# A change to a kernel

A Trainium2 kernel in raw Bass. Each change is traced through the code before it is run; then its result is given, and at the end why.

## The inputs

From the reference program:

~~~python
kernel_name = 'mk_gnn_ffn_d1_gnn_r8_481e9d'
~~~

The reference program's inputs, by name, type and shape:

~~~text
x: float32 [12500, 256]
src: int32 [200000]
dst: int32 [200000]
edge_weight: float32 [200000]
L0_gnn_W1: float32 [256, 256]
L0_gnn_b1: float32 [256]
L0_gnn_W2: float32 [256, 256]
L0_gnn_b2: float32 [256]
L0_ffn_W1: float32 [256, 1024]
L0_ffn_b1: float32 [1024]
L0_ffn_Wg: float32 [1024, 8]
L0_ffn_bg: float32 [8]
L0_ffn_Wd: float32 [8, 1024, 256]
L0_ffn_bd: float32 [8, 256]
~~~

## The kernel

This version passes the check below. Parts that the changes do not touch are left out, as marked.

~~~python
import concourse.bass as bass
from concourse import mybir
from contextlib import ExitStack
P = 128
def bass_gnn_then_routed_ffn(
    nc: bass.Bass,
    x: bass.AP,
    src: bass.AP,
    dst: bass.AP,
    edge_weight: bass.AP,
    gnn_W1: bass.AP,
    gnn_b1: bass.AP,
    gnn_W2: bass.AP,
    gnn_b2: bass.AP,
    ffn_W1: bass.AP,
    ffn_b1: bass.AP,
    ffn_Wg: bass.AP,
    ffn_bg: bass.AP,
    ffn_Wd: bass.AP,
    ffn_bd: bass.AP,
    out: bass.AP,
):
    f32, i32 = mybir.dt.float32, mybir.dt.int32
    ALU, ACT, AX = mybir.AluOpType, mybir.ActivationFunctionType, mybir.AxisListType
    N, C = x.shape
    E = dst.shape[0]
    HID = ffn_W1.shape[1]
    NX = ffn_Wg.shape[1]
    KC = C // P
    KH = HID // P
    T = 4
    GE = T * P
    W = 96
    SLOTS = 8
    HALF = SLOTS // 2
    ITERS = -(-E // (GE * SLOTS))
    NG = ITERS * SLOTS
    NH = NG // HALF
    NB = -(-N // P)
    LAST = N - (NB - 1) * P
    NPAD = NB * P
    DEPTH = 5
    AGG = NPAD + W
    GCH = -(-NG // P)
    TBL = NG + 8
    FULL_ROWS = E // GE
    LAST_EDGES = E - FULL_ROWS * GE
    BODY = (GCH - 1) * P
    TAILG = NG - BODY
    NT = NB + NX - 1
    QB = 4
    RING = 2 * QB
    LB = 7
    PAY = HID + C
    FAR = float(NT * P)
    EPS = 1e-5
    PACK = 14
    KWIN = (N - 1) // W
    LNC = NB // T
    LNI = LNC // SLOTS
    LTAIL = NB - LNC * T
    assert SLOTS == 2 * HALF and HALF == 4 and NB < 256 and NPAD < (1 << PACK)
    assert NB % (2 * LB) == 0 and 0 < TAILG <= 32 and FULL_ROWS > BODY
    assert LNC == LNI * SLOTS and LTAIL == 2 and NT % RING == 1 and NH < P
    xn_d = nc.dram_tensor("xn_scratch", [N, C], f32, kind="Internal").ap()
    h1_d = nc.dram_tensor("h1_scratch", [NPAD, C], f32, kind="Internal").ap()
    pay_d = nc.dram_tensor("pay_scratch", [NPAD, PAY], f32, kind="Internal").ap()
    gtab_d = nc.dram_tensor("group_scratch", [2, GCH * P], i32, kind="Internal").ap()
    ctx = ExitStack()
    with ctx:
        def sb(name, shape, dt=f32):
            return ctx.enter_context(nc.sbuf_tensor(name, shape, dt))
        def ps(name, shape):
            return ctx.enter_context(nc.psum_tensor(name, shape, f32))
        def sem(name):
            return ctx.enter_context(nc.semaphore(name))
# ... lines 77 to 82 left out
        S = sb("S", [P, 2, T, W])
        Sov = sb("Sov", [P, T, W])
        cur = sb("cur", [P, T])
        woff = sb("woff", [P, KWIN + 1])
        regs = sb("regs", [1, NH, 4], i32)
        wins = sb("wins", [1, NG, 2], i32)
        wg1 = sb("wg1", [P, KC, C])
        wg2 = sb("wg2", [P, KC, C])
        w1 = sb("w1", [P, KC, HID])
        wgate = sb("wgate", [P, KH, NX])
        b1col = sb("b1col", [P, KH])
        brow = sb("brow", [P, 2 * C + NX])
        zb = sb("zb", [P, C])
        ident = sb("ident", [P, P])
        ones = sb("ones", [P, P])
        before = sb("before", [P, P])
# ... lines 99 to 106 left out
        zneg = sb("zneg", [P, C])
        zexp = sb("zexp", [P, C])
        work = sb("work", [P, 16 * C])
        HT = work[:, 0:HID].rearrange("p (k n) -> p k n", k=KH)
        hid = work[:, HID:2 * HID].rearrange("p (k n) -> p k n", k=KH)
        payh = work[:, 2 * HID:3 * HID]
        w0 = 3 * HID
        xnT = work[:, w0:w0 + C].rearrange("p (k n) -> p k n", k=KC)
        xn2, x1, xb = (work[:, w0 + C * n:w0 + C * (n + 1)] for n in (1, 2, 3))
        helu, hout = payh[:, 0:C], payh[:, C:2 * C]
        eneg = sb("eneg", [P, C])
        esum = sb("esum", [P, C])
        bstat = sb("bstat", [P, 6])
        bmv = sb("bmv", [P, 2])
        bstd = sb("bstd", [P, 2])
        LG = sb("LG", [P, NB + DEPTH, NX])
        epsc = sb("epsc", [P, 1])
        prefer = sb("prefer", [P, NX])
        tnum = sb("tnum", [P, NT])
        iota_p = sb("iota_p", [P, P])
        node = sb("node", [P, NB])
        lists = sb("lists", [P, 2, NT])
# ... lines 129 to 131 left out
        RW = GCH * GE
        def table(n, dt=f32):
            v = flat[:, n * RW:(n + 1) * RW]
            return (v if dt is f32 else v.bitcast(dt)).rearrange("p (c e) -> p c e", c=GCH)
        rdst_i, rsrc_i, rwgt, rdst, rsrc, rrel = table(0, i32), table(1, i32), table(2), table(3), table(4), table(5)
        def gvec(n, dt=f32):
            v = flat[:, 6 * RW + n * GCH:6 * RW + (n + 1) * GCH]
            return v if dt is f32 else v.bitcast(dt)
        def grow(n, dt=f32):
            v = work[0:1, n * GCH * P:(n + 1) * GCH * P]
            return v if dt is f32 else v.bitcast(dt)
        rflat = rows[:, :, :, :].rearrange("p s t c -> p (s t c)")
        def gate(n):
            return rflat[:, n * NB * NX:(n + 1) * NB * NX].rearrange("p (b e) -> p b e", e=NX)
        def per_node(n):
            return rflat[:, 7 * NB * NX + n * NB:7 * NB * NX + (n + 1) * NB]
        wdk = flat[:, 0:NX * KH * C].rearrange("p (k xc) -> p k xc", k=KH)
        o1 = NX * KH * C
        bd = flat[:, o1:o1 + NX * C]
        o2 = o1 + NX * C
        obuf = flat[:, o2:o2 + QB * C].rearrange("p (b c) -> p b c", b=QB)
        payx = flat[:, o2 + QB * C:o2 + QB * C + QB * PAY].rearrange("p (b f) -> p b f", b=QB)
        o3 = o2 + QB * C
        lane_is = flat[:, o3:o3 + 2 * LB * P].rearrange("p (s b n) -> p s b n", s=2, b=LB)
        o4 = o3 + 2 * LB * P
        tile_is = flat[:, o4:o4 + 4 * LB * NT].rearrange("p (s b v n) -> p s b v n", s=2, b=LB, v=2)
        HTx = work[:, 0:2 * HID].rearrange("p (b k n) -> p b k n", b=2, k=KH)
        assert max(o3 + QB * PAY, o4 + 4 * LB * NT) <= KC * AGG and 6 * RW + 8 * GCH <= KC * AGG
        assert 8 * GCH * P <= 16 * C and 7 * NB * NX + 16 * NB <= SLOTS * T * C
        pA = ps("pA", [P, 2, 512])
        pZ = ps("pZ", [P, 512])
        pT = ps("pT", [P, 512])
        pB = ps("pB", [P, 1024])
        pC = ps("pC", [P, 1024])
        pOV = pZ[:, C:C + KC * W]
        pL = pT[:, 0:2 * NT]
        pLG = pA[:, 1, KC * W:KC * W + NX]
        block = ctx.enter_context(nc.Block())
        s_held = {e.engine: sem(f"held_{n}") for n, e in
                  (("sync", nc.sync), ("pool", nc.gpsimd), ("dve", nc.vector), ("act", nc.scalar))}
        s_const = sem("constants_ready")
        NCONST = 10
        s_rows_clear = sem("edge_rows_padded")
        s_rows = sem("edge_rows_loaded")
        s_w = sem("weights_loaded")
        s_tchain = sem("dve_table_step")
        s_float = sem("edge_rows_float")
        s_tT = sem("table_transposed")
# ... lines 180 to 210 left out
        s_elu = [sem(f"elu_ready_{l}") for l in range(2)]
        s_free = [sem(f"elu_store_done_{l}") for l in range(2)]
        s_eln = [sem(f"elu_step_{l}") for l in range(2)]
# ... lines 214 to 220 left out
        s_xT = sem("block_transposed")
        s_xTc = sem("block_transpose_copied")
        s_hT = sem("hidden_ready")
        s_hb = sem("hidden_biased")
        s_gelu = sem("hidden_activated")
        s_log = sem("logits_ready")
        s_lg = sem("logits_copied")
        s_hback = sem("hidden_transposed_back")
        s_payc = sem("hidden_rows_copied")
        s_payst = sem("hidden_rows_stored")
        s_payfree = sem("hidden_rows_store_done")
        s_gate = sem("dve_gate_step")
        s_dlog = sem("logits_less_max_ready")
        s_gexp = sem("gate_exp_ready")
        s_oh = sem("choice_ready")
        s_rank = sem("ranks_ready")
        s_tile = sem("place_matrices_ready")
        s_lmm = sem("list_products_done")
        s_wd = sem("expert_weights_loaded")
        s_et = sem("dve_expert_table_step")
        s_etr = sem("expert_table_ready")
        s_ids = sem("ids_staged")
        s_pg = [sem(f"payload_gathered_{i}") for i in range(QB)]
        s_eT = sem("expert_tile_transposed")
# ... lines 245 to 249 left out
        s_out = [sem(f"output_scattered_{i}") for i in range(QB)]
        def need(eng, semaphore, value):
            if isinstance(value, int) and value < 1:
                return
            eng.wait_ge(semaphore, value)
        def hold(eng, semaphore, value):
            if isinstance(value, int) and value < 1:
                return
            eng.wait_ge(semaphore, value)
            if not isinstance(value, int):
                eng.sem_inc(s_held[eng.engine], 1)
        class Steps:
            def __init__(self, eng, semaphore):
                self.eng, self.sem, self.base, self.n = eng, semaphore, 0, 0
            def then(self, ins, own=False):
                self.n += 1
                ins.then_inc(self.sem, 1)
                (hold if own else need)(self.eng, self.sem, self.base + self.n)
        def within(value, low, high):
            return nc.s_assert_within(value, low, high, skip_runtime_bounds_check_because=
                                      "windows end at the group's largest dst, which is below the number of nodes")
        def runs(eng, count):
            yield 0
            with eng.Fori(1, count - 1) as i:
                yield i
            yield count - 1
        def flows(k, j):
            return not isinstance(j, int) or j - k < NB
        def half_flags(eng, h):
            v = eng.value_load(regs[0:1, bass.ds(h, 1), 0], min_val=0, max_val=(1 << 17) - 1)
            return v >> 16, (v >> 8) & 255, v & 255
        def overflow_windows(eng, g):
            ws = eng.value_load(wins[0:1, bass.ds(g, 1), 0], min_val=0, max_val=NG * P)
            we = eng.value_load(wins[0:1, bass.ds(g, 1), 1], min_val=0, max_val=NG * P)
            return ws, we
        def ticks(eng, start, end, tick):
            with eng.If(start < end):
                with eng.Fori(start, end) as j:
                    tick(nc.s_assert_within(j, 0, NB - 1, skip_runtime_bounds_check_because=
                                            "the table's last end is the number of blocks"))
        @block.sync
        def _(sp):
            def x_chunk(c):
                return x[bass.ds(c * (T * P), T * P), :].rearrange("(t p) f -> p t f", p=P)
            def xn_chunk(c):
                return xn_d[bass.ds(c * (T * P), T * P), :].rearrange("(t p) f -> p t f", p=P)
            AHEAD = SLOTS - 2
# ... lines 297 to 299 left out
            for to, frm in ((rdst_i, dst), (rsrc_i, src), (rwgt, edge_weight)):
                sp.dma_start(to[:, 0:GCH - 1, :],
                             frm[0:BODY * GE].rearrange("(c p e) -> p c e", p=P, e=GE)).then_inc(s_rows, 16)
                sp.dma_start(to[0:FULL_ROWS - BODY, GCH - 1, :],
                             frm[BODY * GE:FULL_ROWS * GE].rearrange("(p e) -> p e", e=GE)).then_inc(s_rows, 16)
                sp.dma_start(to[FULL_ROWS - BODY:FULL_ROWS - BODY + 1, GCH - 1, 0:LAST_EDGES],
                             frm[FULL_ROWS * GE:E].rearrange("(a e) -> a e", a=1)).then_inc(s_rows, 16)
            for c in range(2, AHEAD):
                sp.dma_start(rows[:, c, :, :], x_chunk(c)).then_inc(s_xin[c], 16)
            for i in runs(sp, LNI):
                for s in range(SLOTS):
                    c = SLOTS * i + s
                    to = (s + AHEAD) % SLOTS
                    if not isinstance(i, int) or c + AHEAD <= LNC:
                        need(sp, s_xst[to], 16 * (i + 1 if s >= 2 else i))
                        if isinstance(i, int) and c + AHEAD == LNC:
                            sp.dma_start(rows[:, to, 0, :], x[LNC * T * P:(NB - 1) * P, :]).then_inc(s_xin[to], 16)
                            sp.dma_start(rows[0:LAST, to, 1, :], x[(NB - 1) * P:N, :]).then_inc(s_xin[to], 16)
                        else:
                            sp.dma_start(rows[:, to, :, :], x_chunk(c + AHEAD)).then_inc(s_xin[to], 16)
                    sp.wait_ge(s_nd, c + 1)
                    sp.wait_ge(s_na, c + 1)
                    sp.wait_ge(s_np, c + 1)
                    sp.dma_start(xn_chunk(c), rows[:, s, :, :]).then_inc(s_xst[s], 16)
            sp.wait_ge(s_nd, LNC + 1)
            sp.wait_ge(s_na, LNC + 1)
            sp.dma_start(xn_d[LNC * T * P:(NB - 1) * P, :], rows[:, 0, 0, :]).then_inc(s_xst[0], 16)
            sp.dma_start(xn_d[(NB - 1) * P:N, :], rows[0:LAST, 0, 1, :]).then_inc(s_xst[0], 16)
            for to, frm in ((wg1, gnn_W1), (wg2, gnn_W2), (w1, ffn_W1), (wgate, ffn_Wg)):
                sp.dma_start(to[:, :, :], frm.rearrange("(k p) n -> p k n", p=P)).then_inc(s_w, 16)
            for at, frm in ((0, gnn_b1), (C, gnn_b2), (2 * C, ffn_bg)):
                n = frm.shape[0]
                sp.dma_start(brow[:, at:at + n], frm.rearrange("(a n) -> a n", a=1).to_broadcast([P, n]))\
                  .then_inc(s_w, 16)
            with nc.allow_non_contiguous_dma(reason="1024 bias values, once"):
                sp.dma_start(b1col[:, :], ffn_b1.rearrange("(k p) -> p k", p=P)).then_inc(s_w, 16)
            sp.sem_inc(s_free[0], 1)
            sp.wait_ge(s_elu[0], 2)
            sp.sem_inc(s_free[0], 1)
            with sp.Fori(0, NB) as b:
                sp.wait_ge(s_elu[0], b + 3)
                sp.dma_start(h1_d[bass.ds(b * P, P), :], hout).then_inc(s_h1st, 16)
                sp.wait_ge(s_h1st, 16 * (b + 1))
                sp.sem_inc(s_free[0], 1)
            sp.sem_inc(s_free[1], 1)
            sp.sem_inc(s_payfree, 1)
            sp.wait_ge(s_elu[1], 1)
            sp.dma_start(xb, x[0:P, :]).then_inc(s_xb, 16)
            def blocks_io(j, load=None, x1_rows=True, hidden_rows=True):
                if x1_rows or load is not None:
                    sp.wait_ge(s_elu[1], j + 2)
                if load is not None:
                    load()
                if x1_rows:
                    sp.dma_start(pay_d[bass.ds((j - 1) * P, P), HID:PAY], x1).then_inc(s_x1st, 16)
                    sp.wait_ge(s_x1st, 16 * j)
                sp.sem_inc(s_free[1], 1)
                sp.wait_ge(s_payc, j + 2)
                if hidden_rows:
                    b = j - DEPTH
                    sp.dma_start(pay_d[bass.ds(b * P, P), 0:HID], payh).then_inc(s_payst, 16)
                    sp.wait_ge(s_payst, 16 * (b + 1))
                sp.sem_inc(s_payfree, 1)
            def load_x(j):
                sp.dma_start(xb, x[bass.ds(j * P, P), :]).then_inc(s_xb, 16)
# ... lines 365 to 380 left out
        def _(pool):
# ... lines 382 to 399 left out
            with nc.allow_non_contiguous_dma(reason="512 values each, once"):
                pool.dma_start(gtab_d[0, :].rearrange("(c p) -> p c", p=P), gvec(7, i32)).then_inc(s_gst, 16)
                pool.dma_start(gtab_d[1, :].rearrange("(c p) -> p c", p=P), gvec(4, i32)).then_inc(s_gst, 16)
            pool.wait_ge(s_gst, 32)
            pool.dma_start(grow(0, i32), gtab_d[0:1, :]).then_inc(s_gld, 16)
            pool.dma_start(grow(1, i32), gtab_d[1:2, :]).then_inc(s_gld, 16)
            for i in runs(pool, LNI):
                for s in range(SLOTS):
                    c = SLOTS * i + s
                    hold(pool, s_nmr, c + 1)
                    pool.tensor_scalar(rows[:, s, T - 1, :], rows[:, s, T - 1, :], mv[:, s % 2, T - 1, 0:1],
                                       rstd[:, s % 2, T - 1:T], ALU.subtract, ALU.mult).then_inc(s_np, 1)
                if isinstance(i, int) and i == 0:
                    pool.wait_ge(s_tcopied, 3 * GCH)
# ... lines 414 to 428 left out
                        hold(pool, s_mm[layer], g + 1)
                        for t in range(T):
                            at = idx[:, s // HALF, s % HALF, t:t + 1]
                            pool.indirect_dma_start(rows[:, s, t, :], None, source,
                                                    bass.IndirectOffsetOnAxis(at, 0))\
                                .then_inc(s_gath[layer][s], 16)
            pool.wait_ge(s_payst, 16 * NB)
            pool.wait_ge(s_x1st, 16 * NB)
            def gather(t, q, r):
                hold(pool, s_ids, t + 1)
                pool.indirect_dma_start(payx[:, q, :], None, pay_d,
                                        bass.IndirectOffsetOnAxis(ids[:, r:r + 1], 0)).then_inc(s_pg[q], 16)
            def scatter(t, q, r):
                hold(pool, s_o, t + 3)
                pool.indirect_dma_start(out, bass.IndirectOffsetOnAxis(ids[:, r:r + 1], 0), obuf[:, q, :],
                                        None, bounds_check=N - 1, oob_is_err=False).then_inc(s_out[q], 16)
            for q in range(QB):
                gather(q, q, q)
# ... lines 447 to 454 left out
        def _(act):
            for n in range(3 * GCH):
# ... lines 457 to 459 left out
                act.activation((tdst, tsrc, twgt)[n // GCH][:, :, c * P:c * P + cnt],
                               pB[:, (n % 2) * 512:(n % 2 + 1) * 512].rearrange("p (t g) -> p t g", t=T)[:, :, 0:cnt],
                               ACT.Copy).then_inc(s_tcopied, 1)
            def root(c, par, n):
                act.wait_ge(s_var, c + 1)
                act.activation(std[:, par, 0:n], mv[:, par, 0:n, 1], ACT.Sqrt, bias=epsc[:, :]).then_inc(s_std, 1)
            def normalise(c, slot, par, n):
                act.wait_ge(s_nmr, c + 1)
                for t in range(1, max(n - 1, 2)):
                    last = act.activation(rows[:, slot, t, :], rows[:, slot, t, :], ACT.Identity,
                                          bias=nmr[:, par, t:t + 1], scale=rstd[:, par, t:t + 1])
                last.then_inc(s_na, 1)
# ... lines 472 to 481 left out
            act.wait_ge(s_regs, 1)
            act.wait_ge(s_const, NCONST)
            def stage_block(layer, j, h):
                act.wait_ge(s_add[layer], HALF * (h + 1) + 2)
                hold(act, s_z[layer], j + 1)
                act.activation(stage[:, :, :], aggT[:, :, bass.ds(j * P, P)], ACT.Copy).then_inc(s_stage[layer], 1)
            def exponent(layer, j):
                act.wait_ge(s_zb[layer], j + 2)
                act.wait_ge(s_elu[layer], j + 1)
                act.activation(zneg[:, :], zb[:, :], ACT.Relu, scale=-1.0).then_inc(s_zneg[layer], 1)
                act.wait_ge(s_zneg[layer], j + 1)
                act.activation(zexp[:, :], zneg[:, :], ACT.Exp, scale=-1.0).then_inc(s_zexp[layer], 1)
            def tick1(j, h):
                if flows(0, j):
                    stage_block(0, j, h)
                exponent(0, j)
                if flows(0, j):
                    hold(act, s_stage[0], j + 2)
                    act.activation(aggT[:, :, bass.ds(j * P, P)], zeros[:, :, :], ACT.Copy).then_inc(s_blkclear, 1)
            def tick2(j, h):
                if flows(0, j):
# ... lines 503 to 505 left out
                if flows(2, j):
                    act.wait_ge(s_var2, j + 1)
                    act.wait_ge(s_xn2, j + 1)
                    act.activation(bstd[:, 0:1], bmv[:, 1:2], ACT.Sqrt, bias=epsc[:, :]).then_inc(s_std2, 1)
                act.wait_ge(s_hback, j + 2)
                act.wait_ge(s_payfree, j + 1)
                act.activation(payh, pC[:, :], ACT.Copy).then_inc(s_payc, 1)
                if flows(4, j):
                    act.wait_ge(s_hb, j + 2)
                    act.wait_ge(s_log, j + 2)
                    act.activation(HT, hid, ACT.Gelu).then_inc(s_gelu, 1)
            for sm in (s_stage[0], s_zexp[0], s_stage[1], s_zexp[1], s_std2, s_gelu, s_payc):
                act.sem_inc(sm, 1)
# ... lines 519 to 530 left out
            def copy_half(t, b2):
                act.wait_ge(s_eT, t + 1)
                act.wait_ge(s_y, t + 1)
                act.activation(HTx[:, b2, 0:KH // 2, :],
                               (pB, pC)[b2][:, 0:512].rearrange("p (k n) -> p k n", k=KH // 2),
                               ACT.Copy).then_inc(s_eTa, 1)
            with act.Fori(0, NT // 2) as i:
                for b2 in range(2):
                    copy_half(2 * i + b2, b2)
            copy_half(NT - 1, 0)
        @block.vector
        def _(dve):
            v = nc.vector
            tc = Steps(dve, s_tchain)
            tc.then(v.memset(epsc[:, :], EPS))
            dve.wait_ge(s_rows, 9 * 16)
            parts = ((P, slice(0, GCH - 1)), (TAILG, slice(GCH - 1, GCH)))
            for n, c in parts:
                v.tensor_copy(rsrc[0:n, c, :], rsrc_i[0:n, c, :]).then_inc(s_float, 1)
                tc.then(v.tensor_copy(rdst[0:n, c, :], rdst_i[0:n, c, :]))
            LO, HI, D, Q = gvec(0), gvec(1), gvec(2), gvec(3)
            LOi, Di, Qi, NVi = gvec(4, i32), gvec(5, i32), gvec(6, i32), gvec(7, i32)
# ... lines 553 to 570 left out
            def statistics(c, slot, par, n):
                for t in range(n):
                    last = v.bn_stats(stats[:, par, t, :], rows[:, slot, t, :])
                lnc.then(last, own=True)
                for t in range(n):
                    last = v.bn_aggr(mv[:, par, t, :], stats[:, par, t, :])
                last.then_inc(s_var, 1)
            def scales(c, slot, par, n):
                dve.wait_ge(s_std, c + 1)
                lnc.then(v.reciprocal(rstd[:, par, 0:n], std[:, par, 0:n]))
                v.scalar_tensor_tensor(out=nmr[:, par, 0:n], in0=mv[:, par, 0:n, 0], scalar=-1.0,
                                       in1=rstd[:, par, 0:n], op0=ALU.mult, op1=ALU.mult).then_inc(s_nmr, 1)
                v.tensor_scalar(rows[:, slot, 0, :], rows[:, slot, 0, :], mv[:, par, 0, 0:1], rstd[:, par, 0:1],
                                ALU.subtract, ALU.mult).then_inc(s_nd, 1)
# ... lines 585 to 615 left out
            FL = LOf[:, 0:NH]
# ... lines 617 to 646 left out
            def build_S(layer, g, half):
                dve.wait_ge(s_mm[layer], g + (SLOTS - 1))
                for t in range(T):
                    last = v.tensor_scalar(S[:, half, t, :], iota_w[:, :], tdst[:, t, bass.ds(g, 1)],
                                           twgt[:, t, bass.ds(g, 1)], ALU.is_equal, ALU.mult)
                last.then_inc(s_S[layer], 1)
            def overflow(layer, g, base):
                ws, we = overflow_windows(dve, g)
                with dve.If(ws < we):
                    with dve.Fori(ws, we) as w:
                        k = within(w - ws + 1, 1, KWIN)
                        v.tensor_scalar(cur[:, :], tdst[:, :, bass.ds(g, 1)].rearrange("p t g -> p (t g)"),
                                        woff[:, bass.ds(k, 1)], None, ALU.subtract).then_inc(s_ovc[layer], 1)
                        dve.wait_ge(s_ovc[layer], w + 1)
                        for t in range(T):
# ... lines 662 to 670 left out
            def edges_half(layer, h, half, bases, with_overflow):
                for u in range(HALF):
                    g = HALF * h + u
                    build_S(layer, g + 1, (u + 1) % 2)
                    hold(dve, s_add[layer], g + 2)
                    if with_overflow:
                        overflow(layer, g, bases[u])
                    dve.wait_ge(s_mm[layer], g + 1 + SLOTS)
                    to = aggT[:, :, bass.ds(bases[u], W)]
                    v.tensor_tensor(to, to, pA[:, u % 2, 0:KC * W].rearrange("p (k n) -> p k n", k=KC), ALU.add)\
                     .then_inc(s_add[layer], 1)
            def stage_idx(layer, h, half):
                v.tensor_copy(idx[:, half, :, :], tsrc[:, :, bass.ds(h * HALF, HALF)].rearrange("p t g -> p g t"))\
                 .then_inc(s_idx[layer], 1)
            def z_biased(layer, j):
                dve.wait_ge(s_z[layer], j + 1)
                dve.wait_ge(s_zexp[layer], j + 1)
                dve.wait_ge(s_elu[layer], j + 1)
                v.tensor_tensor(zb[:, :], pZ[:, 0:C], brow[:, layer * C:(layer + 1) * C], ALU.add)\
                 .then_inc(s_zb[layer], 1)
            def elu(layer, j, to):
                dve.wait_ge(s_zexp[layer], j + 2)
                v.tensor_scalar(eneg[:, :], zexp[:, :], -1.0, None, ALU.add).then_inc(s_eln[layer], 1)
                if layer == 0:
                    dve.wait_ge(s_free[0], j + 1)
                dve.wait_ge(s_eln[layer], j + 1)
                return v.scalar_tensor_tensor(out=to, in0=zb[:, :], scalar=0.0, in1=eneg[:, :],
                                              op0=ALU.max, op1=ALU.add)
            def tick1(j):
                z_biased(0, j)
                elu(0, j, hout).then_inc(s_elu[0], 1)
            bc = Steps(dve, s_tick)
            def tick2(j):
# ... lines 704 to 706 left out
                if flows(3, j):
                    dve.wait_ge(s_xT, j + 1)
                    dve.wait_ge(s_hT, j + 1)
                    v.tensor_copy(xnT, pT[:, 0:C].rearrange("p (k n) -> p k n", k=KC)).then_inc(s_xTc, 1)
                if flows(4, j):
                    dve.wait_ge(s_hT, j + 1)
                    dve.wait_ge(s_gelu, j + 1)
                    v.tensor_tensor(hid, pB[:, :].rearrange("p (k n) -> p k n", k=KH),
                                    b1col[:, :].unsqueeze(2).to_broadcast([P, KH, P]), ALU.add).then_inc(s_hb, 1)
                if flows(1, j):
                    bc.then(elu(1, j, esum[:, :]))
                if flows(2, j):
                    dve.wait_ge(s_std2, j + 2)
                    bc.then(v.reciprocal(bstd[:, 1:2], bstd[:, 0:1]))
                    dve.wait_ge(s_xT, j + 1)
                    v.tensor_scalar(xn2, x1, bmv[:, 0:1], bstd[:, 1:2], ALU.subtract, ALU.mult).then_inc(s_xn2, 1)
                if flows(1, j):
                    dve.wait_ge(s_xb, 16 * (j + 1))
                    dve.wait_ge(s_free[1], j + 1)
                    dve.wait_ge(s_xn2, j + 2)
                    v.tensor_tensor(x1, esum[:, :], xb, ALU.add).then_inc(s_elu[1], 1)
                    dve.wait_ge(s_elu[1], j + 2)
                    bc.then(v.bn_stats(bstat[:, :], x1), own=True)
                    v.bn_aggr(bmv[:, :], bstat[:, :]).then_inc(s_var2, 1)
                dve.wait_ge(s_log, j + 2)
                v.tensor_tensor(LG[:, bass.ds(j, 1), :].rearrange("p b e -> p (b e)"), pLG,
                                brow[:, 2 * C:2 * C + NX], ALU.add).then_inc(s_lg, 1)
            for layer in range(2):
                if layer:
                    dve.wait_ge(s_blkclear, NB)
                    dve.wait_ge(s_w, 8 * 16)
                    for s in range(SLOTS):
                        dve.wait_ge(s_gath[0][s], 16 * T * ITERS)
# ... lines 740 to 764 left out
            gc = Steps(dve, s_gate)
            dve.wait_ge(s_lg, NB + DEPTH + 1)
            dve.wait_ge(s_mm[1], NG + SLOTS)
            lg = LG[:, DEPTH:DEPTH + NB, :]
            DL, EX, SC, OH, CNT, INC, PL = (gate(n) for n in range(7))
            MX, EM, SM, RS, GATE, SMX, VAL, AT, FARV, PLACE, TIL, LAN, NUM = (per_node(n) for n in range(13))
            PLi, TLi = (per_node(n).bitcast(i32) for n in (13, 14))
            def wide(a):
                return a.unsqueeze(2).to_broadcast([P, NB, NX])
            def across(a):
                return a.unsqueeze(1).to_broadcast([P, NB, NX])
# ... lines 776 to 784 left out
            gc.then(v.tensor_tensor(SC, SC, wide(SMX), ALU.is_equal))
            v.tensor_tensor(OH, SC, wide(VAL), ALU.mult).then_inc(s_oh, 1)
            gc.then(v.tensor_reduce(SM, EX, axis=AX.X, op=ALU.add))
            gc.then(v.reciprocal(RS, SM))
            gc.then(v.tensor_tensor(GATE, EM, RS, ALU.mult))
            dve.wait_ge(s_rank, 1)
            HB = NB // 2
            for n in range(2):
                gc.then(v.tensor_copy(CNT[:, n * HB:(n + 1) * HB, :],
                                      pC[:, n * 512:n * 512 + HB * NX].rearrange("p (b e) -> p b e", e=NX)))
            for e in range(NX):
                last = v.tensor_tensor_scan(INC[:, :, e], CNT[:, :, e], CNT[:, :, e], 0.0, ALU.add, ALU.bypass)
            gc.then(last)
            gc.then(v.tensor_tensor(PL, INC, CNT, ALU.subtract))
            n_e, tiles, ends, starts, first = (eneg[:, 8 * n:8 * n + NX] for n in range(5))
            ti, tj = (eneg[:, 8 * n:8 * n + NX].bitcast(i32) for n in (5, 6))
            assert NX == 8
            gc.then(v.tensor_scalar(n_e, INC[:, NB - 1, :], float(P - 1), None, ALU.add))
            gc.then(v.tensor_copy(ti, n_e))
            gc.then(v.tensor_scalar(tj, ti, 7, None, ALU.arith_shift_right))
            gc.then(v.tensor_copy(tiles, tj))
            gc.then(v.tensor_tensor_scan(ends, tiles, tiles, 0.0, ALU.add, ALU.bypass))
# ... lines 807 to 818 left out
            gc.then(v.tensor_copy(TIL, TLi))
            gc.then(v.scalar_tensor_tensor(out=LAN, in0=TIL, scalar=-float(P), in1=PLACE,
                                           op0=ALU.mult, op1=ALU.add))
            gc.then(v.tensor_scalar(NUM, node[:, :], -float(N), None, ALU.add))
            for i in runs(dve, NB // (2 * LB)):
                for n in range(2):
                    need(dve, s_lmm, 2 * i + n - 1)
                    v.tensor_tensor(lane_is[:, n, :, :],
                                    iota_p[:, :].unsqueeze(1).to_broadcast([P, LB, P]),
                                    LAN[:, bass.ds((2 * i + n) * LB, LB)].unsqueeze(2).to_broadcast([P, LB, P]),
                                    ALU.is_equal)
                    for k in range(LB):
                        b = (2 * i + n) * LB + k
                        for u, value in ((0, NUM), (1, GATE)):
                            last = v.tensor_scalar(tile_is[:, n, k, u, :], tnum[:, :], TIL[:, bass.ds(b, 1)],
                                                   value[:, bass.ds(b, 1)], ALU.is_equal, ALU.mult)
                    last.then_inc(s_tile, 1)
            et = Steps(dve, s_et)
            starts = starts[0:1, :]
            ex, tmp = work[0:1, 0:NT], work[0:1, C:C + NT]
            et.then(v.memset(ex, 0.0))
            for e in range(1, NX):
                et.then(v.tensor_scalar(tmp, tnum[0:1, :], starts[:, e:e + 1], None, ALU.is_ge))
                et.then(v.tensor_tensor(ex, ex, tmp, ALU.add))
            v.tensor_scalar(etab[0:1, :], ex, float(C), None, ALU.mult).then_inc(s_etr, 1)
            dve.wait_ge(s_lmm, NB // LB)
            et.then(v.tensor_scalar(lists[:, 0, :], pL[:, 0:NT], float(N), None, ALU.add))
            et.then(v.tensor_copy(lists[:, 1, :], pL[:, NT:2 * NT]))
            def stage_ids(t, r):
                v.tensor_copy(ids[:, r:r + 1], lists[:, 0, bass.ds(t, 1)]).then_inc(s_ids, 1)
            for q in range(QB):
                stage_ids(q, q)
            dve.wait_ge(s_wd, 16 * (KH + 1))
            dve.wait_ge(s_etr, 1)
            def copy_half(t, b2):
                dve.wait_ge(s_eT, t + 1)
                v.tensor_copy(HTx[:, b2, KH // 2:KH, :],
                              (pB, pC)[b2][:, 512:1024].rearrange("p (k n) -> p k n", k=KH // 2)).then_inc(s_eTd, 1)
            def output(t, q):
                ec = dve.value_load(etab[0:1, bass.ds(t, 1)], min_val=0, max_val=(NX - 1) * C)
                dve.wait_ge(s_y, t + 3)
                v.tensor_tensor(obuf[:, q, :], pA[:, q % 2, 0:C], bd[:, bass.ds(ec, C)], ALU.add).then_inc(s_yb, 1)
                dve.wait_ge(s_yb, t + 1)
                v.scalar_tensor_tensor(out=obuf[:, q, :], in0=obuf[:, q, :], scalar=lists[:, 1, bass.ds(t, 1)],
                                       in1=payx[:, q, HID:PAY], op0=ALU.mult, op1=ALU.add).then_inc(s_o, 1)
            copy_half(0, 0)
            for i in runs(dve, NT // RING):
# ... lines 866 to 875 left out
        def _(pe):
# ... lines 877 to 892 left out
            pe.wait_ge(s_regs, 1)
            pe.wait_ge(s_const, NCONST)
            for sm in (s_xT, s_hT, s_z[0], s_z[1], s_log, s_hback):
                pe.sem_inc(sm, 1)
            pe.sem_inc(s_y, 2)
            def products(slot, Sx, to, semaphore):
                for k in range(KC):
                    for t in range(T):
                        last = mm(to[:, k * W:(k + 1) * W], rows[:, slot, t, k * P:(k + 1) * P], Sx[:, t, :],
                                  start=(t == 0), stop=(t == T - 1))
                last.then_inc(semaphore, 1)
            def z_part(layer, j):
                wg = (wg1, wg2)[layer]
                pe.wait_ge(s_stage[layer], j + 2)
                pe.wait_ge(s_zb[layer], j + 2)
                for k in range(KC):
                    last = mm(pZ[:, 0:C], stage[:, k, :], wg[:, k, :], start=(k == 0), stop=(k == KC - 1))
                last.then_inc(s_z[layer], 1)
            def tick1(j):
                z_part(0, j)
            def tick2(j):
                if flows(4, j - 1):
                    pe.wait_ge(s_gelu, j + 1)
                pe.wait_ge(s_payc, j + 1)
                for m in range(KH):
                    last = nc.tensor.transpose(pC[:, m * P:(m + 1) * P], HT[:, m, :], ident[:, :])
                last.then_inc(s_hback, 1)
                if flows(3, j):
                    pe.wait_ge(s_xTc, j + 2)
                pe.wait_ge(s_lg, j + 1)
                for m in range(KH):
                    last = mm(pLG, HT[:, m, :], wgate[:, m, :], start=(m == 0), stop=(m == KH - 1))
                last.then_inc(s_log, 1)
                if flows(3, j):
                    pe.wait_ge(s_hb, j + 2)
                    for m in range(KH):
                        for k in range(KC):
                            last = mm(pB[:, m * P:(m + 1) * P], w1[:, k, m * P:(m + 1) * P], xnT[:, k, :],
                                      start=(k == 0), stop=(k == KC - 1))
                    last.then_inc(s_hT, 1)
                if flows(0, j):
                    z_part(1, j)
                if flows(2, j):
                    pe.wait_ge(s_xn2, j + 2)
                    for k in range(KC):
                        last = nc.tensor.transpose(pT[:, k * P:(k + 1) * P], xn2[:, k * P:(k + 1) * P], ident[:, :])
                    last.then_inc(s_xT, 1)
            def edges_half(layer, i, h, half, with_overflow):
                for u in range(HALF):
                    s, g = half * HALF + u, HALF * h + u
                    pe.wait_ge(s_gath[layer][s], 16 * T * (i + 1))
# ... lines 944 to 966 left out
            pe.wait_ge(s_oh, 1)
            pe.wait_ge(s_payc, NB + DEPTH + 1)
            pe.wait_ge(s_hb, NB + 5)
            HB = NB // 2
# ... lines 971 to 973 left out
                              gate(3)[:, n * HB:(n + 1) * HB, :].rearrange("p b e -> p (b e)"), start=True, stop=True)
            last.then_inc(s_rank, 1)
            pe.wait_ge(s_xTc, NB + 3)
            for i in runs(pe, NB // (2 * LB)):
                for n in range(2):
                    pe.wait_ge(s_tile, 2 * i + n + 1)
                    for k in range(LB):
                        outer = isinstance(i, int)
                        last = mm(pL, lane_is[:, n, k, :], tile_is[:, n, k, :, :].rearrange("p v n -> p (v n)"),
                                  start=(outer and i == 0 and n == 0 and k == 0),
                                  stop=(outer and i > 0 and n == 1 and k == LB - 1))
                    last.then_inc(s_lmm, 1)
            pe.wait_ge(s_wd, 16 * (KH + 1))
            pe.wait_ge(s_etr, 1)
            def transpose_tile(i, q):
                pe.wait_ge(s_pg[q], 16 * (i + 1))
                for m in range(KH):
                    last = nc.tensor.transpose((pB, pC)[q % 2][:, m * P:(m + 1) * P],
                                               payx[:, q, m * P:(m + 1) * P], ident[:, :])
                last.then_inc(s_eT, 1)
            def expert(t, q):
                ec = pe.value_load(etab[0:1, bass.ds(t, 1)], min_val=0, max_val=(NX - 1) * C)
                pe.wait_ge(s_o, t + 1)
                pe.wait_ge(s_eTa, t + 1)
                pe.wait_ge(s_eTd, t + 1)
                for m in range(KH):
                    last = mm(pA[:, q % 2, 0:C], HTx[:, q % 2, m, :], wdk[:, m, bass.ds(ec, C)],
                              start=(m == 0), stop=(m == KH - 1))
                last.then_inc(s_y, 1)
# ... lines 1003 to 1008 left out
_INS = ['x', 'src', 'dst', 'edge_weight', 'L0_gnn_W1', 'L0_gnn_b1', 'L0_gnn_W2', 'L0_gnn_b2',
        'L0_ffn_W1', 'L0_ffn_b1', 'L0_ffn_Wg', 'L0_ffn_bg', 'L0_ffn_Wd', 'L0_ffn_bd']
def kernel(**inputs):
# ... lines 1012 to 1017 left out
    for name in _INS:
        a = _np.ascontiguousarray(inputs[name])
        arrays[f"in_{name}_dram"] = a
        args.append(nc.dram_tensor(f"in_{name}_dram", a.shape, _mybir.dt.from_np(a.dtype), kind="ExternalInput").ap())
    args.append(nc.dram_tensor("out_0_dram", inputs['x'].shape, _mybir.dt.float32, kind="ExternalOutput").ap())
# ... lines 1023 to 1027 left out
~~~

## The check

Each version is built for the chip and then run in the instruction-level simulator with its race detector on. The run must end, and the outputs must be finite and agree with the reference within bounds. A version can fail by a data race, a semaphore race, a deadlock, NaN or inf, wrong values, a read of memory that it has not written, or a refusal by the build. The simulator fills memory that was never written with NaN and refuses most reads of bytes that still belong to an earlier tile.

## Change 1, to the kernel above

~~~diff
--- before.py
+++ after.py
@@ -53,6 +53,9 @@
     LB = 7
     PAY = HID + C
     FAR = float(NT * P)
+    PG = P + NX
+    PERB = 512 // PG
+    FUSED = 2 * PERB
     EPS = 1e-5
     PACK = 14
     KWIN = (N - 1) // W
@@ -60,7 +63,7 @@
     LNI = LNC // SLOTS
     LTAIL = NB - LNC * T
     assert SLOTS == 2 * HALF and HALF == 4 and NB < 256 and NPAD < (1 << PACK)
-    assert NB % (2 * LB) == 0 and 0 < TAILG <= 32 and FULL_ROWS > BODY
+    assert NB % (2 * LB) == 0 and C + (KH - FUSED) * P <= 512 and 0 < TAILG <= 32 and FULL_ROWS > BODY
     assert LNC == LNI * SLOTS and LTAIL == 2 and NT % RING == 1 and NH < P
     xn_d = nc.dram_tensor("xn_scratch", [N, C], f32, kind="Internal").ap()
     h1_d = nc.dram_tensor("h1_scratch", [NPAD, C], f32, kind="Internal").ap()
@@ -89,7 +92,7 @@
         wg1 = sb("wg1", [P, KC, C])
         wg2 = sb("wg2", [P, KC, C])
         w1 = sb("w1", [P, KC, HID])
-        wgate = sb("wgate", [P, KH, NX])
+        identg = sb("identg", [P, KH, PG])
         b1col = sb("b1col", [P, KH])
         brow = sb("brow", [P, 2 * C + NX])
         zb = sb("zb", [P, C])
@@ -114,11 +117,10 @@
         xnT = work[:, w0:w0 + C].rearrange("p (k n) -> p k n", k=KC)
         xn2, x1, xb = (work[:, w0 + C * n:w0 + C * (n + 1)] for n in (1, 2, 3))
         helu, hout = payh[:, 0:C], payh[:, C:2 * C]
-        eneg = sb("eneg", [P, C])
-        esum = sb("esum", [P, C])
         bstat = sb("bstat", [P, 6])
         bmv = sb("bmv", [P, 2])
         bstd = sb("bstd", [P, 2])
+        lgpart = sb("lgpart", [P, 2, NX])
         LG = sb("LG", [P, NB + DEPTH, NX])
         epsc = sb("epsc", [P, 1])
         prefer = sb("prefer", [P, NX])
@@ -154,6 +156,7 @@
         o3 = o2 + QB * C
         lane_is = flat[:, o3:o3 + 2 * LB * P].rearrange("p (s b n) -> p s b n", s=2, b=LB)
         o4 = o3 + 2 * LB * P
+        in_tile = work[:, 0:2 * LB * NT].rearrange("p (s b n) -> p s b n", s=2, b=LB)
         tile_is = flat[:, o4:o4 + 4 * LB * NT].rearrange("p (s b v n) -> p s b v n", s=2, b=LB, v=2)
         HTx = work[:, 0:2 * HID].rearrange("p (b k n) -> p b k n", b=2, k=KH)
         assert max(o3 + QB * PAY, o4 + 4 * LB * NT) <= KC * AGG and 6 * RW + 8 * GCH <= KC * AGG
@@ -165,12 +168,13 @@
         pC = ps("pC", [P, 1024])
         pOV = pZ[:, C:C + KC * W]
         pL = pT[:, 0:2 * NT]
+        pF = pC[:, :].rearrange("p (b n) -> p b n", b=2)[:, :, 0:PERB * PG].rearrange("p b (c g) -> p b c g", g=PG)
         pLG = pA[:, 1, KC * W:KC * W + NX]
         block = ctx.enter_context(nc.Block())
         s_held = {e.engine: sem(f"held_{n}") for n, e in
                   (("sync", nc.sync), ("pool", nc.gpsimd), ("dve", nc.vector), ("act", nc.scalar))}
         s_const = sem("constants_ready")
-        NCONST = 10
+        NCONST = 11
         s_rows_clear = sem("edge_rows_padded")
         s_rows = sem("edge_rows_loaded")
         s_w = sem("weights_loaded")
@@ -224,6 +228,7 @@
         s_hb = sem("hidden_biased")
         s_gelu = sem("hidden_activated")
         s_log = sem("logits_ready")
+        s_lgp = sem("logits_parts_ready")
         s_lg = sem("logits_copied")
         s_hback = sem("hidden_transposed_back")
         s_payc = sem("hidden_rows_copied")
@@ -234,7 +239,9 @@
         s_gexp = sem("gate_exp_ready")
         s_oh = sem("choice_ready")
         s_rank = sem("ranks_ready")
+        s_in = sem("in_tile_ready")
         s_tile = sem("place_matrices_ready")
+        s_tgate = sem("gate_matrices_ready")
         s_lmm = sem("list_products_done")
         s_wd = sem("expert_weights_loaded")
         s_et = sem("dve_expert_table_step")
@@ -325,7 +332,8 @@
             sp.wait_ge(s_na, LNC + 1)
             sp.dma_start(xn_d[LNC * T * P:(NB - 1) * P, :], rows[:, 0, 0, :]).then_inc(s_xst[0], 16)
             sp.dma_start(xn_d[(NB - 1) * P:N, :], rows[0:LAST, 0, 1, :]).then_inc(s_xst[0], 16)
-            for to, frm in ((wg1, gnn_W1), (wg2, gnn_W2), (w1, ffn_W1), (wgate, ffn_Wg)):
+            for to, frm in ((wg1, gnn_W1), (wg2, gnn_W2), (w1, ffn_W1),
+                            (identg[:, :, P:PG], ffn_Wg)):
                 sp.dma_start(to[:, :, :], frm.rearrange("(k p) n -> p k n", p=P)).then_inc(s_w, 16)
             for at, frm in ((0, gnn_b1), (C, gnn_b2), (2 * C, ffn_bg)):
                 n = frm.shape[0]
@@ -432,6 +440,14 @@
                             pool.indirect_dma_start(rows[:, s, t, :], None, source,
                                                     bass.IndirectOffsetOnAxis(at, 0))\
                                 .then_inc(s_gath[layer][s], 16)
+            for i in runs(pool, NB // (2 * LB)):
+                for n in range(2):
+                    c = 2 * i + n
+                    hold(pool, s_lmm, c - 1)
+                    hold(pool, s_in, c + 1)
+                    pool.tensor_tensor(tile_is[:, n, :, 1, :], in_tile[:, n, :, :],
+                                       per_node(4)[:, bass.ds(c * LB, LB)].unsqueeze(2).to_broadcast([P, LB, NT]),
+                                       ALU.mult).then_inc(s_tgate, 1)
             pool.wait_ge(s_payst, 16 * NB)
             pool.wait_ge(s_x1st, 16 * NB)
             def gather(t, q, r):
@@ -509,7 +525,9 @@
                     act.activation(bstd[:, 0:1], bmv[:, 1:2], ACT.Sqrt, bias=epsc[:, :]).then_inc(s_std2, 1)
                 act.wait_ge(s_hback, j + 2)
                 act.wait_ge(s_payfree, j + 1)
-                act.activation(payh, pC[:, :], ACT.Copy).then_inc(s_payc, 1)
+                act.activation(payh[:, 0:FUSED * P].rearrange("p (b c n) -> p b c n", b=2, n=P), pF[:, :, :, 0:P],
+                               ACT.Copy)
+                act.activation(payh[:, FUSED * P:], pT[:, C:C + (KH - FUSED) * P], ACT.Copy).then_inc(s_payc, 1)
                 if flows(4, j):
                     act.wait_ge(s_hb, j + 2)
                     act.wait_ge(s_log, j + 2)
@@ -543,6 +561,8 @@
             v = nc.vector
             tc = Steps(dve, s_tchain)
             tc.then(v.memset(epsc[:, :], EPS))
+            dve.wait_ge(s_const, 3)
+            v.tensor_copy(identg[:, :, 0:P], ident[:, :].unsqueeze(1).to_broadcast([P, KH, P])).then_inc(s_const, 1)
             dve.wait_ge(s_rows, 9 * 16)
             parts = ((P, slice(0, GCH - 1)), (TAILG, slice(GCH - 1, GCH)))
             for n, c in parts:
@@ -690,11 +710,11 @@
                  .then_inc(s_zb[layer], 1)
             def elu(layer, j, to):
                 dve.wait_ge(s_zexp[layer], j + 2)
-                v.tensor_scalar(eneg[:, :], zexp[:, :], -1.0, None, ALU.add).then_inc(s_eln[layer], 1)
+                v.tensor_scalar(zexp[:, :], zexp[:, :], -1.0, None, ALU.add).then_inc(s_eln[layer], 1)
                 if layer == 0:
                     dve.wait_ge(s_free[0], j + 1)
                 dve.wait_ge(s_eln[layer], j + 1)
-                return v.scalar_tensor_tensor(out=to, in0=zb[:, :], scalar=0.0, in1=eneg[:, :],
+                return v.scalar_tensor_tensor(out=to, in0=zb[:, :], scalar=0.0, in1=zexp[:, :],
                                               op0=ALU.max, op1=ALU.add)
             def tick1(j):
                 z_biased(0, j)
@@ -714,7 +734,7 @@
                     v.tensor_tensor(hid, pB[:, :].rearrange("p (k n) -> p k n", k=KH),
                                     b1col[:, :].unsqueeze(2).to_broadcast([P, KH, P]), ALU.add).then_inc(s_hb, 1)
                 if flows(1, j):
-                    bc.then(elu(1, j, esum[:, :]))
+                    bc.then(elu(1, j, zb[:, :]))
                 if flows(2, j):
                     dve.wait_ge(s_std2, j + 2)
                     bc.then(v.reciprocal(bstd[:, 1:2], bstd[:, 0:1]))
@@ -724,13 +744,18 @@
                     dve.wait_ge(s_xb, 16 * (j + 1))
                     dve.wait_ge(s_free[1], j + 1)
                     dve.wait_ge(s_xn2, j + 2)
-                    v.tensor_tensor(x1, esum[:, :], xb, ALU.add).then_inc(s_elu[1], 1)
+                    v.tensor_tensor(x1, zb[:, :], xb, ALU.add).then_inc(s_elu[1], 1)
                     dve.wait_ge(s_elu[1], j + 2)
                     bc.then(v.bn_stats(bstat[:, :], x1), own=True)
                     v.bn_aggr(bmv[:, :], bstat[:, :]).then_inc(s_var2, 1)
-                dve.wait_ge(s_log, j + 2)
-                v.tensor_tensor(LG[:, bass.ds(j, 1), :].rearrange("p b e -> p (b e)"), pLG,
-                                brow[:, 2 * C:2 * C + NX], ALU.add).then_inc(s_lg, 1)
+                dve.wait_ge(s_payc, j + 2)
+                hold(dve, s_log, j + 2)
+                v.tensor_reduce(lgpart[:, 0, :], pF[:, :, :, P:PG].rearrange("p b c e -> p e b c"),
+                                axis=AX.XY, op=ALU.add)
+                v.tensor_tensor(lgpart[:, 1, :], pLG, brow[:, 2 * C:2 * C + NX], ALU.add).then_inc(s_lgp, 1)
+                dve.wait_ge(s_lgp, j + 1)
+                v.tensor_tensor(LG[:, bass.ds(j, 1), :].rearrange("p b e -> p (b e)"), lgpart[:, 0, :],
+                                lgpart[:, 1, :], ALU.add).then_inc(s_lg, 1)
             for layer in range(2):
                 if layer:
                     dve.wait_ge(s_blkclear, NB)
@@ -796,8 +821,8 @@
                 last = v.tensor_tensor_scan(INC[:, :, e], CNT[:, :, e], CNT[:, :, e], 0.0, ALU.add, ALU.bypass)
             gc.then(last)
             gc.then(v.tensor_tensor(PL, INC, CNT, ALU.subtract))
-            n_e, tiles, ends, starts, first = (eneg[:, 8 * n:8 * n + NX] for n in range(5))
-            ti, tj = (eneg[:, 8 * n:8 * n + NX].bitcast(i32) for n in (5, 6))
+            n_e, tiles, ends, starts, first = (zexp[:, 8 * n:8 * n + NX] for n in range(5))
+            ti, tj = (zexp[:, 8 * n:8 * n + NX].bitcast(i32) for n in (5, 6))
             assert NX == 8
             gc.then(v.tensor_scalar(n_e, INC[:, NB - 1, :], float(P - 1), None, ALU.add))
             gc.then(v.tensor_copy(ti, n_e))
@@ -822,20 +847,21 @@
             gc.then(v.tensor_scalar(NUM, node[:, :], -float(N), None, ALU.add))
             for i in runs(dve, NB // (2 * LB)):
                 for n in range(2):
-                    need(dve, s_lmm, 2 * i + n - 1)
-                    v.tensor_tensor(lane_is[:, n, :, :],
-                                    iota_p[:, :].unsqueeze(1).to_broadcast([P, LB, P]),
-                                    LAN[:, bass.ds((2 * i + n) * LB, LB)].unsqueeze(2).to_broadcast([P, LB, P]),
-                                    ALU.is_equal)
-                    for k in range(LB):
-                        b = (2 * i + n) * LB + k
-                        for u, value in ((0, NUM), (1, GATE)):
-                            last = v.tensor_scalar(tile_is[:, n, k, u, :], tnum[:, :], TIL[:, bass.ds(b, 1)],
-                                                   value[:, bass.ds(b, 1)], ALU.is_equal, ALU.mult)
-                    last.then_inc(s_tile, 1)
+                    c = 2 * i + n
+                    need(dve, s_lmm, c - 1)
+                    need(dve, s_tgate, c - 1)
+                    def blocks(a, width):
+                        return a[:, bass.ds(c * LB, LB)].unsqueeze(2).to_broadcast([P, LB, width])
+                    v.tensor_tensor(in_tile[:, n, :, :], tnum[:, :].unsqueeze(1).to_broadcast([P, LB, NT]),
+                                    blocks(TIL, NT), ALU.is_equal).then_inc(s_in, 1)
+                    v.tensor_tensor(lane_is[:, n, :, :], iota_p[:, :].unsqueeze(1).to_broadcast([P, LB, P]),
+                                    blocks(LAN, P), ALU.is_equal)
+                    hold(dve, s_in, c + 1)
+                    v.tensor_tensor(tile_is[:, n, :, 0, :], in_tile[:, n, :, :], blocks(NUM, NT), ALU.mult)\
+                     .then_inc(s_tile, 1)
             et = Steps(dve, s_et)
             starts = starts[0:1, :]
-            ex, tmp = work[0:1, 0:NT], work[0:1, C:C + NT]
+            ex, tmp = zneg[0:1, 0:NT], zneg[0:1, NT:2 * NT]
             et.then(v.memset(ex, 0.0))
             for e in range(1, NX):
                 et.then(v.tensor_scalar(tmp, tnum[0:1, :], starts[:, e:e + 1], None, ALU.is_ge))
@@ -914,14 +940,17 @@
                 if flows(4, j - 1):
                     pe.wait_ge(s_gelu, j + 1)
                 pe.wait_ge(s_payc, j + 1)
-                for m in range(KH):
-                    last = nc.tensor.transpose(pC[:, m * P:(m + 1) * P], HT[:, m, :], ident[:, :])
-                last.then_inc(s_hback, 1)
+                pe.wait_ge(s_lg, j + 1)
+                for m in range(FUSED):
+                    mm(pF[:, m // PERB, m % PERB, :], HT[:, m, :], identg[:, m, :], start=True, stop=True)
                 if flows(3, j):
                     pe.wait_ge(s_xTc, j + 2)
-                pe.wait_ge(s_lg, j + 1)
-                for m in range(KH):
-                    last = mm(pLG, HT[:, m, :], wgate[:, m, :], start=(m == 0), stop=(m == KH - 1))
+                for m in range(FUSED, KH):
+                    at = C + (m - FUSED) * P
+                    last = nc.tensor.transpose(pT[:, at:at + P], HT[:, m, :], ident[:, :])
+                last.then_inc(s_hback, 1)
+                for m in range(FUSED, KH):
+                    last = mm(pLG, HT[:, m, :], identg[:, m, P:PG], start=(m == FUSED), stop=(m == KH - 1))
                 last.then_inc(s_log, 1)
                 if flows(3, j):
                     pe.wait_ge(s_hb, j + 2)
@@ -934,6 +963,7 @@
                     z_part(1, j)
                 if flows(2, j):
                     pe.wait_ge(s_xn2, j + 2)
+                    pe.wait_ge(s_payc, j + 2)
                     for k in range(KC):
                         last = nc.tensor.transpose(pT[:, k * P:(k + 1) * P], xn2[:, k * P:(k + 1) * P], ident[:, :])
                     last.then_inc(s_xT, 1)
@@ -977,6 +1007,7 @@
             for i in runs(pe, NB // (2 * LB)):
                 for n in range(2):
                     pe.wait_ge(s_tile, 2 * i + n + 1)
+                    pe.wait_ge(s_tgate, 2 * i + n + 1)
                     for k in range(LB):
                         outer = isinstance(i, int)
                         last = mm(pL, lane_is[:, n, k, :], tile_is[:, n, k, :, :].rearrange("p v n -> p (v n)"),
~~~

### Trace

**Step 1. The diff in order.** Derived sizes: `KC*W` and the views give KC=2, C=256. HID=1024, KH=8, NX=8. The asserts leave NB=98, so NT=105.
- Constants: PG=136, PERB=3, FUSED=6, with a new assert.
- `wgate` becomes `identg` [P,8,136]. `eneg` and `esum` go, `lgpart` comes.
- Views: `in_tile` on `work`, `pF` on `pC`.
- NCONST 10 to 11; semaphores `s_lgp`, `s_in`, `s_tgate`.
- SP: the gate weights go to `identg[:, :, P:PG]`.
- Pool: a loop writes `tile_is[..., 1, :]`.
- ACT: the `payh` copy splits over `pF` and `pT`.
- DVE: fills `identg`; ELU runs in `zexp` and `zb`; logits are summed in parts; gate temporaries move to `zexp`; place matrices are rebuilt; `ex`, `tmp` move to `zneg`.
- PE: six fused products into `pC`, two transposes into `pT`, a shorter `pLG` chain, extra waits.

**Step 2. Shapes and space.** 256+2*128=512, so the assert holds. `pF` takes 3*136=408 columns of each bank, and no product crosses a 2 KiB bank. `in_tile` needs 2*7*105=1470 of 4096 columns. SBUF growth is 4352+64-256-2048=2112 bytes per partition. Some allocations are left out, so the exact total cannot be formed. The large ones (among them about 101120 for `flat`, 32768 rows, 16384 work, about 19200 edge tables if those have the expected shape) point near 208,000 bytes, with a few KiB of small buffers to come, against about 212,800. That is tight, and nothing printed exceeds it.

**Step 3. `identg`.** Does the DVE read `ident` before it is made? It waits for `s_const` 3; the increments are in lines left out. The DVE increment follows that wait, so it cannot help reach 3. The printed other waits are at NCONST=11, all increments. A hidden wait between 4 and 10 cannot be judged. The DMA fills columns 128:136 and the DVE 0:128, which are disjoint; `s_w` still gets eight increments.

**Step 4. ELU in place.** Tick j: `z_biased` writes `zb`, ACT makes `zneg` and then `zexp` (`s_zexp` j+2). `elu` waits for j+2, rewrites `zexp`, waits on `s_eln`, then writes `zb` in layer 1. Could ACT still read `zb`? Exp waited for `s_zneg`, so Relu had finished. Could ACT overwrite `zexp` early? `exponent` at j+1 waits for `s_elu` j+2, which follows the last reader. `z_biased` at j+1 also waits for `s_elu` j+2, incremented by the `x1` add that reads `zb`. `bc.then` orders elu before that add. Both aliases hold.

**Step 5. PE tick j against `pC`.** PE waits for `s_payc` j+1 (ACT read of tick j-1) and `s_lg` j+1 (DVE read of tick j-1). Each fused product has start and stop, so clearing the bank's written bits harms no open sum; the PSUM page says bits, not data, are cleared. Column 0:128 is HT transposed, 128:136 a partial logit. At tick 0, a middle tick and the last (102) all six chunks are written before being read. ACT reads `pF`, increments `s_payc` on its second copy, and its queue is strict FIFO. DVE waits for `s_payc` j+2 before reducing, so the two engines never meet in a bank.

**Step 6. `pT`, now shared by two readers.** PE writes 256:512 after `s_xTc` j+2 (DVE copy of tick j) and `s_payc` j+1 (ACT copy of tick j-1). Later it writes 0:256 only after `s_payc` j+2. The DVE copy in tick j+1 waits for `s_xT` j+2, after that write and so after ACT's read. For j at least 101 there is no `s_xTc` wait; the last xnT copy was awaited at tick 100. No collision.

**Step 7. Does the new waiting close a cycle?** DVE tick j ends on `s_payc` j+2. That needs `s_hback` j+2, hence `s_xTc` j+2 from earlier in the same DVE tick and `s_lg` j+1 from the previous one. It also needs `s_payfree` j+1 from SP tick j-1, which needs `s_payc` j+1. ACT's earlier waits on `s_var2` and `s_xn2` at j+1 belong to DVE tick j-1. PE's `s_payc` j+2 wait stands after its own `s_hback`. ACT's Gelu, which needs `s_hb`, comes after the `payh` copy. No cycle on printed lines; three lines each of ACT's and DVE's tick2 are left out.

**Step 8. Logits.** The view `p e b c` reduced over XY gives [P,8] into `lgpart[:, 0, :]`. `s_lgp` is j+1 after tick j, matching the wait, and its increment sits on the second of two FIFO instructions. Chunks 6 and 7 start at m==FUSED. The 6+2 chunks plus bias make the old sum, rounded in another order. Rewriting `lgpart` in the next tick follows `s_log`, gated by `s_lg`. `pLG` keeps its `s_xTc` wait before the write, so edge reads of pA bank 1 stay ordered. HT is overwritten only after `s_log`, incremented past all its readers.

**Step 9. Place matrices.** Chunks 0 to 13. c=0 and c=1 skip the reuse waits. At c=2 DVE waits for `s_lmm` 1 and `s_tgate` 1; at c=13, for 12 and 12. This covers PE's reads, Pool's read of `in_tile`, and DVE's own read through `s_tile`. Pool waits for `s_in` c+1 and `s_lmm` c-1, then multiplies by `per_node(4)`, which is GATE in the list order and was finished under `gc`. All Pool operands are SBUF. PE waits for both `s_tile` and `s_tgate` at c+1. DVE waits for its own `s_in` before reading `in_tile`.

**Step 10. Reuse around that loop.** `in_tile` covers HT and part of `hid`; the DVE passed the final `s_log`. `HTx` overwrites it after `s_eT`, behind all list products and so behind every Pool read. `payx` overlaps `tile_is`; its gathers wait on `s_ids`, after `s_lmm` 14. Gate temporaries in `zexp` and `ex`/`tmp` in `zneg` (210 of 256 columns) start after the last Exp was awaited. Rank products reuse `pC` after `s_oh` and the last `s_payc`. Pool's loop precedes its payload waits, and nothing it needs depends on gathers.

**Step 11. Fused identity products on junk.** Could early ticks spread NaN? The old `pLG` products read the same HT in the same ticks, and only LG rows from DEPTH on and blocks from j-DEPTH=0 on are used, so junk rows never reach the output. Whether `mm` keeps full fp32 is in left-out lines.

**Step 12. Forecast.** No fault was found. The riskiest access is PE's write into `pT` beside ACT's new read of the same bank; `pe.wait_ge(s_payc, j + 2)` closes it. The residual risks are the meaning of `s_const` 3 and the tight SBUF total. A pass is expected.

Verdict before the run: it passes the check (chance of passing: 80 in 100).

### Result

The version passed the check.

## Why change 1 passed

A near version failed with a data race:

~~~text
RaceCondition: Single-core race (core 0)
WRITE(work) without proper synchronization with prior op READ(work) which is Pool instruction #3200, but this WRITE is only synchronized with Pool instructions through #3199.
Prior Instruction I-815 :  PL TensorTensor wait:S[in_tile_ready]>=13 out=[dt.float32@aggT_set+21353:[[25280, 128], [210, 7], [1, 105]]] in=[dt.float32@work_set:[[4096, 128], [1, 735]], dt.float32@rows_set+5964:[[8192, 128], [1, 7], [0, 105]]] op=AluOpType.mult  update:S[gate_matrices_ready]++1
Current Instruction I-5631 : DVE Memset out=[dt.float32@work_set:[[4096, 1], [1, 105]]] mode=Const constant=0  update:S[dve_expert_table_step]++1
~~~

From that version to this one:

~~~diff
--- before.py
+++ after.py
@@ -862,5 +862,5 @@
             et = Steps(dve, s_et)
             starts = starts[0:1, :]
-            ex, tmp = work[0:1, 0:NT], work[0:1, C:C + NT]
+            ex, tmp = zneg[0:1, 0:NT], zneg[0:1, NT:2 * NT]
             et.then(v.memset(ex, 0.0))
             for e in range(1, NX):
~~~

The easiest place to break was the scratch row written just after the place-matrix loop. Pool now reads `in_tile`, a view of `work`. The DVE's last reuse wait is at c=13, `need(dve, s_tgate, c - 1)`, which is 12, so it covers Pool chunks 0 to 11 only. The DVE then reaches `et.then(v.memset(ex, 0.0))` with no wait for chunks 12 and 13. `ex, tmp = zneg[0:1, 0:NT], zneg[0:1, NT:2 * NT]` keeps those writes out of `work`.

The near version had `work[0:1, 0:NT]`. Its message names Pool's read I-815, waiting for `in_tile_ready` >= 13, so c=12, n=0, over `work` 0:735. The DVE memset I-5631 writes columns 0:105 of partition 0. The old `tmp`, columns 256:361, lies in the same half. Chunk 13 reads 735:1470 and meets neither.

The deciding rule comes from code and message: a write over bytes that another engine reads needs a wait covering that engine's last read. The next writer of `work`, `HTx`, has one: it waits for `s_eT`, PE transposes only after its list products, and PE waited there for `s_tgate` 14. `zneg` was last read by Exp, which the DVE awaited through `s_zexp`.

The trace in hindsight. The forecast was right. Step 10 decided it, in part. It showed that `HTx` stands behind every Pool read, and that `ex`/`tmp` in `zneg` start after the last Exp. It did not say that the DVE leaves the loop with only 12 of 14 `s_tgate` increments awaited, which is why `work` would race. Step 12 ranked the `pT` write as riskiest instead.

Recounted: 2112 bytes of growth, 1470 columns of `in_tile`, reuse waits of 12 and 12 at c=13, 103 ticks with the last at 102.

Steps 3, 7 and 11 leaned on left-out lines, and step 2 on assumed table sizes. The pass settles, for the build and simulator, the doubts over `s_const` 3 and the SBUF total; the chip was not run.

To carry over. When work moves to a second engine that reads a shared scratch buffer, count which of its last reads the loop's reuse waits leave uncovered, then check every later writer of those bytes, small temporaries included.
